# Third buffer for the token rows that are scattered to the expert regions, with their destinations and semaphores

A Trainium2 kernel in raw Bass, reviewed for correctness before it was run.

## The reference

~~~python
import numpy as np
import jax
import jax.numpy as jnp
def _softmax(x, axis=-1):
    return jax.nn.softmax(x, axis=axis)
def _gelu(x):
    return jax.nn.gelu(x, approximate=True)
def _silu(x):
    return jax.nn.silu(x)
def _sigmoid(x):
    return jax.nn.sigmoid(x)
def _layernorm(x, axis=-1, eps=1e-05):
    m = jnp.mean(x, axis=axis, keepdims=True)
    v = jnp.var(x, axis=axis, keepdims=True)
    return (x - m) / jnp.sqrt(v + eps)
def _scatter_add(tgt, idx, src, axis=0):
    return tgt.at[idx].add(src)
def _segment_sum(src, seg, n):
    return jax.ops.segment_sum(src, seg, n)
kernel_name = 'mk_xattn_ffn_d1_seqx_r8_934b3d'
def setup_inputs(seed: int=0):
    np.random.seed(seed)
    _w = jnp.asarray
    def _rec_inputs():
        import jax
        import jax.numpy as jnp
        _rk = jax.random.key(seed)
        x = -0.0002928 + 1 * jax.random.normal(jax.random.fold_in(_rk, 1), (64, 64, 128), jnp.float32)
        _lenS = 64 - jax.random.randint(jax.random.fold_in(_rk, 7), (64,), 0, max(1, 64 // 4) + 1, jnp.int32)
        _lenS2 = 64 - jax.random.randint(jax.random.fold_in(_rk, 8), (64,), 0, max(1, 64 // 4) + 1, jnp.int32)
        _ctx_1024P = jax.random.normal(jax.random.fold_in(_rk, 11), (64, 16, 128), jnp.float32)
        _ctx_1024c = jax.random.dirichlet(jax.random.fold_in(_rk, 511), 0.3 * jnp.ones((16,), jnp.float32), (64, 64))
        _ctx_1024t = jnp.einsum('bsk,bkd->bsd', _ctx_1024c, _ctx_1024P)
        _ctx_1024t = _ctx_1024t * jax.lax.rsqrt(jnp.mean(jnp.square(_ctx_1024t)) + 1e-12) * 0.953939
        ctx_1024 = -1.39393e-06 + 0.999914 * (_ctx_1024t + 0.3 * jax.random.normal(jax.random.fold_in(_rk, 611), (64, 64, 128), jnp.float32))
        return (x, ctx_1024)
    x, ctx_1024 = _rec_inputs()
    def _L0_xattn_setup():
        import jax, jax.numpy as jnp
        import numpy as np
        import math
        D_MODEL = 128
        N_HEADS = 16
        HEAD_DIM = D_MODEL // N_HEADS
        WINDOW = 64
        B, S = (2, 256)
        def _window_mask(seq_len: int, w: int) -> jnp.ndarray:
            idx = jnp.arange(seq_len)
            return jnp.abs(idx[:, None] - idx[None, :]) <= w
        key = jax.random.key(seed)
        ks = jax.random.split(key, 11)
        s = 1.0 / math.sqrt(D_MODEL)
        return {'query': jax.random.normal(ks[0], (B, S, D_MODEL), jnp.float32), 'key': jax.random.normal(ks[1], (B, S, D_MODEL), jnp.float32), 'value': jax.random.normal(ks[2], (B, S, D_MODEL), jnp.float32), 'Wq': jax.random.normal(ks[3], (D_MODEL, D_MODEL), jnp.float32) * s, 'bq': jnp.zeros((D_MODEL,), jnp.float32), 'Wk': jax.random.normal(ks[4], (D_MODEL, D_MODEL), jnp.float32) * s, 'bk': jnp.zeros((D_MODEL,), jnp.float32), 'Wv': jax.random.normal(ks[5], (D_MODEL, D_MODEL), jnp.float32) * s, 'bv': jnp.zeros((D_MODEL,), jnp.float32), 'Wo': jax.random.normal(ks[6], (D_MODEL, D_MODEL), jnp.float32) * s, 'bo': jnp.zeros((D_MODEL,), jnp.float32)}
    _L0_xattn_all = _L0_xattn_setup()
    _L0_xattn_in = {k: v for k, v in _L0_xattn_all.items() if k in ('Wq', 'bq', 'Wk', 'bk', 'Wv', 'bv', 'Wo', 'bo')}
    del _L0_xattn_all
    def _L0_ffn_setup():
        import jax, jax.numpy as jnp
        import numpy as np
        D_MODEL = 128
        EXPERT_DIM = 256
        N_EXPERTS = 8
        LN_EPS = 1e-05
        def _bit_quant(W):
            scale = jnp.clip(jnp.mean(jnp.abs(W), axis=-1, keepdims=True), 1e-05, None)
            w_q = jnp.clip(jnp.round(W / scale), -1.0, 1.0) * scale
            return W + jax.lax.stop_gradient(w_q - W)
        key = jax.random.key(seed)
        ks = jax.random.split(key, 7)
        x = jax.random.normal(ks[0], (4, 256, D_MODEL), dtype=jnp.float32)
        shared_w1 = jax.random.normal(ks[1], (EXPERT_DIM, D_MODEL), dtype=jnp.float32) / np.sqrt(EXPERT_DIM)
        shared_w2 = jax.random.normal(ks[2], (D_MODEL, EXPERT_DIM), dtype=jnp.float32) / np.sqrt(D_MODEL)
        expert_w1 = jax.random.normal(ks[3], (N_EXPERTS, EXPERT_DIM, D_MODEL), dtype=jnp.float32) / np.sqrt(EXPERT_DIM)
        expert_w2 = jax.random.normal(ks[4], (N_EXPERTS, D_MODEL, EXPERT_DIM), dtype=jnp.float32) / np.sqrt(D_MODEL)
        router_w = 0.02 * jax.random.normal(ks[5], (N_EXPERTS, D_MODEL), dtype=jnp.float32)
        ln_gamma = jnp.ones((D_MODEL,), dtype=jnp.float32)
        ln_beta = jnp.zeros((D_MODEL,), dtype=jnp.float32)
        return {'x': x, 'shared_w1': shared_w1, 'shared_w2': shared_w2, 'expert_w1': expert_w1, 'expert_w2': expert_w2, 'router_w': router_w, 'ln_gamma': ln_gamma, 'ln_beta': ln_beta}
    _L0_ffn_all = _L0_ffn_setup()
    _L0_ffn_in = {k: v for k, v in _L0_ffn_all.items() if k in ('shared_w1', 'shared_w2', 'expert_w1', 'expert_w2', 'router_w', 'ln_gamma', 'ln_beta')}
    del _L0_ffn_all
    return {'x': x, 'ctx_1024': ctx_1024, 'L0_xattn_Wq': _L0_xattn_in['Wq'], 'L0_xattn_bq': _L0_xattn_in['bq'], 'L0_xattn_Wk': _L0_xattn_in['Wk'], 'L0_xattn_bk': _L0_xattn_in['bk'], 'L0_xattn_Wv': _L0_xattn_in['Wv'], 'L0_xattn_bv': _L0_xattn_in['bv'], 'L0_xattn_Wo': _L0_xattn_in['Wo'], 'L0_xattn_bo': _L0_xattn_in['bo'], 'L0_ffn_shared_w1': _L0_ffn_in['shared_w1'], 'L0_ffn_shared_w2': _L0_ffn_in['shared_w2'], 'L0_ffn_expert_w1': _L0_ffn_in['expert_w1'], 'L0_ffn_expert_w2': _L0_ffn_in['expert_w2'], 'L0_ffn_router_w': _L0_ffn_in['router_w'], 'L0_ffn_ln_gamma': _L0_ffn_in['ln_gamma'], 'L0_ffn_ln_beta': _L0_ffn_in['ln_beta']}
def reference(x, ctx_1024, L0_xattn_Wq, L0_xattn_bq, L0_xattn_Wk, L0_xattn_bk, L0_xattn_Wv, L0_xattn_bv, L0_xattn_Wo, L0_xattn_bo, L0_ffn_shared_w1, L0_ffn_shared_w2, L0_ffn_expert_w1, L0_ffn_expert_w2, L0_ffn_router_w, L0_ffn_ln_gamma, L0_ffn_ln_beta):
    import jax
    import jax.numpy as jnp
    def _L0_xattn_ref(query, key, value, Wq, bq, Wk, bk, Wv, bv, Wo, bo):
        import jax, jax.numpy as jnp
        import numpy as np
        import math
        D_MODEL = 128
        N_HEADS = 16
        HEAD_DIM = D_MODEL // N_HEADS
        WINDOW = 64
        B, S = (2, 256)
        def _window_mask(seq_len: int, w: int) -> jnp.ndarray:
            idx = jnp.arange(seq_len)
            return jnp.abs(idx[:, None] - idx[None, :]) <= w
        b, s, _ = query.shape
        Q = (query @ Wq.T + bq).reshape(b, s, N_HEADS, HEAD_DIM).transpose(0, 2, 1, 3)
        K = (key @ Wk.T + bk).reshape(b, s, N_HEADS, HEAD_DIM).transpose(0, 2, 1, 3)
        V = (value @ Wv.T + bv).reshape(b, s, N_HEADS, HEAD_DIM).transpose(0, 2, 1, 3)
        scale = 1.0 / math.sqrt(HEAD_DIM)
        scores = jnp.einsum('bhqd,bhkd->bhqk', Q, K) * scale
        mask = _window_mask(s, WINDOW)
        scores = jnp.where(mask[None, None], scores, jnp.float32(-jnp.inf))
        attn = jax.nn.softmax(scores, axis=-1)
        out = jnp.einsum('bhqk,bhkd->bhqd', attn, V)
        out = out.transpose(0, 2, 1, 3).reshape(b, s, D_MODEL)
        return out @ Wo.T + bo
    def _L0_ffn_ref(x, shared_w1, shared_w2, expert_w1, expert_w2, router_w, ln_gamma, ln_beta):
        import jax, jax.numpy as jnp
        import numpy as np
        D_MODEL = 128
        EXPERT_DIM = 256
        N_EXPERTS = 8
        LN_EPS = 1e-05
        def _bit_quant(W):
            scale = jnp.clip(jnp.mean(jnp.abs(W), axis=-1, keepdims=True), 1e-05, None)
            w_q = jnp.clip(jnp.round(W / scale), -1.0, 1.0) * scale
            return W + jax.lax.stop_gradient(w_q - W)
        mu = jnp.mean(x, axis=-1, keepdims=True)
        var = jnp.mean(jnp.square(x - mu), axis=-1, keepdims=True)
        h = (x - mu) / jnp.sqrt(var + LN_EPS) * ln_gamma + ln_beta
        sw1, sw2 = (_bit_quant(shared_w1), _bit_quant(shared_w2))
        shared_out = jax.nn.silu(jnp.einsum('btd,fd->btf', h, sw1)) @ sw2.T
        probs = jax.nn.softmax(h @ router_w.T, axis=-1)
        top_prob = jnp.max(probs, axis=-1)
        top_idx = jnp.argmax(probs, axis=-1)
        ew1, ew2 = (_bit_quant(expert_w1), _bit_quant(expert_w2))
        h1 = jax.nn.silu(jnp.einsum('btd,efd->ebtf', h, ew1))
        eo = jnp.einsum('ebtf,edf->ebtd', h1, ew2)
        gate = jax.nn.one_hot(top_idx, N_EXPERTS, dtype=h.dtype) * top_prob[..., None]
        routed_out = jnp.einsum('ebtd,bte->btd', eo, gate)
        return shared_out + routed_out
    x = x + _L0_xattn_ref(_layernorm(x, axis=-1), ctx_1024, ctx_1024, L0_xattn_Wq, L0_xattn_bq, L0_xattn_Wk, L0_xattn_bk, L0_xattn_Wv, L0_xattn_bv, L0_xattn_Wo, L0_xattn_bo)
    x = x + _L0_ffn_ref(_layernorm(x, axis=-1), L0_ffn_shared_w1, L0_ffn_shared_w2, L0_ffn_expert_w1, L0_ffn_expert_w2, L0_ffn_router_w, L0_ffn_ln_gamma, L0_ffn_ln_beta)
    return x
_drawn_inputs = setup_inputs
def setup_inputs(seed=0):
    import zlib
    import numpy as np
    out = dict(_drawn_inputs(seed))
    spreads = {'L0_xattn_bq': (0.0, 0.341),
     'L0_xattn_bk': (0.0, 0.8),
     'L0_xattn_bv': (0.0, 0.1),
     'L0_xattn_bo': (0.0, 0.1),
     'L0_ffn_ln_gamma': (1.0, 0.2),
     'L0_ffn_ln_beta': (0.0, 0.336)}
    factors = {}
    for name, (base, spread) in spreads.items():
        noise = np.random.default_rng([zlib.crc32(name.encode()), seed]).standard_normal(out[name].shape)
        drawn = base * np.exp(spread * noise) if base else spread * noise
        out[name] = jnp.asarray(drawn.astype(out[name].dtype))
    for name, factor in factors.items():
        out[name] = (out[name] * factor).astype(out[name].dtype)
    return out
~~~

## The kernel before

This version passed the check below.

Parts that the change does not touch are left out, as marked.

~~~python
from contextlib import ExitStack
import concourse.bass as bass
from concourse import mybir
ALU = mybir.AluOpType
ACT = mybir.ActivationFunctionType
X = mybir.AxisListType.X
F32 = mybir.dt.float32
F16 = mybir.dt.float16
BF16 = mybir.dt.bfloat16
I32 = mybir.dt.int32
P = 128
D = 128
S = 64
HEADS, HD = 16, 8
QUADS = HEADS // 4
TILE = 128
CH = 256
NB = CH // S
EXPERTS = 8
FE = 256
BLOCKS = EXPERTS + 1
LN_EPS = 1e-5
VW = HD + 1
LNE = 4.1588830833596715
ROW = 2 * D + 4
GATE, TOKEN = 2 * D, 2 * D + 1
def block_program(nc, x_in, ctx_in, wts_in, ffn_in, out):
    TOKENS = out.shape[0]
    NCH = TOKENS // CH
    NT = TOKENS // TILE
    LATER_SLOTS = NT - 1
    SLOTS = EXPERTS + LATER_SLOTS
    STEPS = -(-SLOTS // 2)
    FIXED = EXPERTS // 2
    ROWBUFS = 6
    NOWHERE = float(2 * TOKENS)
    SCALE = float(HD) ** -0.5
    SLOTS3 = 3
    qk_dram = nc.dram_tensor("qk_terms", (SLOTS3, 2, 4, P, CH), F16).ap()
    by_expert = nc.dram_tensor("rows_by_expert", (EXPERTS * TOKENS, ROW), F32).ap()
    with ExitStack() as stack:
        def sb(name, shape, dt=F32):
            return stack.enter_context(nc.sbuf_tensor(name, shape, dt))
        def sem(name):
            return stack.enter_context(nc.semaphore(name))
        ident = sb("ident", [P, P])
        identb = sb("identb", [P, P], BF16)
        wts = sb("wts", [P, WTS])
        wT = wts[:, 0:3 * P].rearrange("p (i c) -> p i c", i=3)
        woT = wts[:, 3 * P:4 * P]
        bo_row = wts[:, 4 * P:5 * P]
        rwT = wts[:, 5 * P:5 * P + EXPERTS]
        b_col = wts[:, 5 * P + 8:5 * P + 10]
        bv_col = wts[:, 5 * P + 10:5 * P + 11]
# ... lines 55 to 66 left out
        t2 = sb("t2", [P, BLOCKS, 2, D])
        zeros = sb("zeros", [P, ROW])
        lne = sb("lne", [P, 1])
        warm = sb("warm", [P, 1])
        x_all = sb("x_all", [P, NCH, 2, D])
        c_t = sb("c_t", [P, NCH, CH])
        x_res = sb("x_res", [P, 2, 2, D])
        stats = sb("stats", [P, 2, 6])
        mv = sb("mv", [P, 2, 2, 2])
# ... lines 76 to 82 left out
        qk_hl = sb("qk_hl", [P, 2, 2, 2, CH], F16)
        q_t = sb("q_t", [P, SLOTS3, QUADS, CH], F16)
        k_t = sb("k_t", [P, SLOTS3, QUADS, NB, 4, S], F16)
        v_t = sb("v_t", [P, 2, NB, 2 * QUADS, 2, VW])
        negmax = sb("negmax", [P, 2, P], BF16)
        negmaxT = sb("negmaxT", [P, 2, P], BF16)
        sel = sb("sel", [P, HEADS // 2, 2, S], BF16)
        e_t = sb("e_t", [P, 2, 2, 4, 2, S])
        rden = sb("rden", [P, HEADS])
        attn = sb("attn", [P, 2, 2, HEADS, HD])
        attnT = sb("attnT", [P, CH])
        stats2 = sb("stats2", [P, 2, 6])
        mv2 = sb("mv2", [P, 2, 2])
        w2var = sb("w2var", [P, 2])
        rstd2 = sb("rstd2", [P, 2])
        rows = sb("rows", [P, 2, 2, ROW])
        hT32 = sb("hT32", [P, CH])
        top = sb("top", [P, 2])
        shifted = sb("shifted", [P, 2, EXPERTS])
        is_top = sb("is_top", [P, 2, EXPERTS])
        first = sb("first", [P, 2])
        onehot_b = sb("onehot_b", [P, 2, EXPERTS], BF16)
        expo = sb("expo", [P, 2, EXPERTS])
        expsum = sb("expsum", [P, 2])
        seen = sb("seen", [P, EXPERTS], BF16)
        seen2 = sb("seen2", [P, EXPERTS], BF16)
        pos8m = sb("pos8m", [P, 2, EXPERTS])
        dest = sb("dest", [P, 2, 2], I32)
        before = sb("before", [P, P], BF16)
        ones_b = sb("ones_b", [P, P], BF16)
        rank8 = sb("rank8", [P, EXPERTS])
        region8 = sb("region8", [P, EXPERTS])
        thr = sb("thr", [P, EXPERTS, NT - 1])
        tri8 = sb("tri8", [P, EXPERTS, EXPERTS])
        slot_no = sb("slot_no", [P, LATER_SLOTS])
        part_no = sb("part_no", [P, 1])
        cnt = sb("cnt", [P, EXPERTS])
        over = sb("over", [P, EXPERTS, NT - 1])
        tiles8 = sb("tiles8", [P, EXPERTS])
        prod8 = sb("prod8", [P, EXPERTS, EXPERTS])
        upto8 = sb("upto8", [P, EXPERTS])
        next8 = sb("next8", [P, EXPERTS])
        sl_ge = sb("sl_ge", [P, LATER_SLOTS, EXPERTS])
# ... lines 126 to 139 left out
        sl_base = sb("sl_base", [P, LATER_SLOTS])
        tab = sb("tab", [1, 2, LATER_SLOTS], I32)
        in_rows = sb("in_rows", [P, ROWBUFS, 2, ROW])
        h32 = sb("h32", [P, 2, CH])
        h_hi = sb("h_hi", [P, 2, CH], F16)
# ... lines 145 to 148 left out
        o_idx_f = sb("o_idx_f", [P, 2])
        o_idx = sb("o_idx", [P, 2, 2], I32)
        banks = [stack.enter_context(nc.psum_tensor(f"bank{i}", [P, 512], F32)) for i in range(8)]
        A = banks[0:2]
        ST = banks[2:4]
        AV = banks[4]
        M0, M1, M2 = banks[5:8]
        XT = (banks[0], banks[7])
        F1 = ((banks[1], banks[2]), (banks[3], banks[4]))
        YY = (banks[5], banks[6])
        wts_loaded = sem("wts_loaded")
        ffn_w_loaded = [sem(f"ffn_w_loaded{i}") for i in range(BLOCKS)]
        x_loaded = [sem(f"x_loaded{i}") for i in range(7)]
        c_loaded = [sem(f"c_loaded{i}") for i in range(7)]
        q_stored = [sem(f"q_stored{i}") for i in range(SLOTS3)]
        k_stored = [sem(f"k_stored{i}") for i in range(SLOTS3)]
        terms_loaded = [sem(f"terms_loaded{i}") for i in range(SLOTS3)]
        region_cleared = sem("region_cleared")
        scattered = [sem("scattered0"), sem("scattered1")]
        rows_loaded = [sem("rows_loaded0"), sem("rows_loaded1")]
        rows_free = sem("rows_free")
        out_stored = [sem("out_stored0"), sem("out_stored1")]
        consts = sem("consts")
        ident_ready = sem("ident_ready")
        zeros_ready = sem("zeros_ready")
        k_zeroed = sem("k_zeroed")
        vconsts = sem("vconsts")
        bv_proj = sem("bv_proj")
        bo_ready = sem("bo_ready")
        w_abs_done = sem("w_abs_done")
        w_rows_done = sem("w_rows_done")
        w2_scaled = sem("w2_scaled")
        w_turned = sem("w_turned")
        weights_done = sem("weights_done")
# ... lines 183 to 214 left out
        pos_done = sem("pos_done")
        dest_done = sem("dest_done")
        row_done = sem("row_done")
        seen_done = sem("seen_done")
        carried = sem("carried")
        chain = sem("chain")
        st_chain = sem("st_chain")
        st2_chain = sem("st2_chain")
        pick_chain = sem("pick_chain")
        gate_chain = sem("gate_chain")
# ... lines 225 to 242 left out
        LATE = NCH + 2
        LATER = {2 * e - 1: e for e in range(1, BLOCKS)}
        def chunks(eng, body):
            for c in range(LATE):
                body(c, c % 2, c)
        def twos(c, r, shift):
            return (c + (shift + 2 - (r + shift) % 2)) * 8
        def uses(c):
# ... lines 251 to 253 left out
        def v_sums(hp):
            return M1[64 * hp:64 * hp + 64, 0:CH].rearrange("p (x d) -> p x d", d=HD)
        def v_part(r, hp, lo=0, hi=HD):
            return v_t[64 * hp:64 * hp + 64, r].rearrange("p b pr hp d -> p hp (b pr) d")[:, hp, :, lo:hi]
        def attn_bank(c):
            return M1 if c < NCH - 1 else ST[0]
        def y_bank(c):
            return M0 if c < NCH - 1 else ST[1]
        def has(j):
            return 0 <= j < NCH
        GROUPS = ((0, 1), (1, 4), (4, 8), (8, 10), (10, 12), (12, 14), (14, NCH))
        def group_of(k):
# ... lines 266 to 268 left out
        def landed(u):
            return sum(16 * len(tiles(w)) for w in range(u % 2, u + 1, 2))
        def steps(body):
            for u in range(STEPS):
# ... lines 273 to 275 left out
        def _(sp):
# ... lines 277 to 327 left out
            def clear_regions():
                for e in range(EXPERTS):
                    sp.dma_start(by_expert[e * TOKENS:e * TOKENS + TILE], zeros[:, :]).then_inc(region_cleared, 16)
            def body(c, r, k):
                if has(k + 3):
                    store_terms(c + 3, 0)
                    store_terms(c + 3, 1)
                if has(k + 2):
                    if k == 0:
                        sp.wait_ge(k_zeroed, 3)
                    load_terms(c + 2)
                if k == 0:
                    clear_regions()
                if k in (1, 3, 5, 7):
                    load_x(3 + k // 2)
                    load_c(3 + k // 2)
                if k % 2 == 0 and k < 2 * BLOCKS - 4:
                    load_ffn_weights(2 + k // 2)
            chunks(sp, body)
            sp.wait_ge(scattered[0], NCH * 16)
            sp.wait_ge(scattered[1], NCH * 16)
            def body(u, m, r):
                if u >= 2:
                    sp.wait_ge(h_turned, u - 1)
                    carry_waits(sp)
                sp.wait_ge(rows_free, u + 1)
                carry_waits(sp)
                if u == FIXED:
                    sp.wait_ge(tab_done, 1)
                for i in tiles(u):
                    if u < FIXED:
                        row = (2 * u + i) * TOKENS
                        rows_of = by_expert[row:row + TILE]
                    else:
                        k = 2 * (u - FIXED) + i
                        row = sp.value_load(tab[0:1, 0, k:k + 1], min_val=0, max_val=EXPERTS * TOKENS - TILE)
                        rows_of = by_expert[bass.ds(row, TILE), :]
                    sp.dma_start(in_rows[:, m, i, :], rows_of).then_inc(rows_loaded[r], 16)
            steps(body)
            for u in (STEPS - 2, STEPS - 1):
                sp.wait_ge(out_stored[u % 2], landed(u))
        @block.gpsimd
        def _(pool):
            n = [0]
# ... lines 372 to 375 left out
            words = lambda a: a.bitcast(F32)
            nc.gpsimd.memset(minus_half[:, :], -0.5)
            then(nc.gpsimd.memset(ident[:, :], 0.0))
            nc.gpsimd.affine_select(out=ident[:, :], in_=ident[:, :], compare_op=ALU.not_equal, fill=1.0,
                                    base=0, pattern=[[-1, P]], channel_multiplier=1).then_inc(ident_ready, 1)
            nc.gpsimd.memset(ones_b[:, :], 1.0)
            nc.gpsimd.memset(words(k_t[:, 0].rearrange("p q b m s -> p (q b m s)")), 0.0).then_inc(k_zeroed, 1)
            def x_scale(c, r, k):
                pool.wait_ge(stats_done, c + 1)
                if k >= 2:
                    pool.wait_ge(xn_ready, c - 1)
                nc.gpsimd.tensor_tensor(rstd[:, r], veps[:, r], minus_half[:, :], ALU.pow).then_inc(rstd_done, 1)
                pool.wait_ge(rstd_done, c * 2 + 1)
                nc.gpsimd.tensor_tensor(nmr[:, r], negmean[:, r], rstd[:, r], ALU.mult).then_inc(rstd_done, 1)
            x_scale(0, 0, 0)
            pool.wait_ge(ident_ready, 1)
            nc.gpsimd.tensor_copy(identb[:, :], ident[:, :])
            nc.gpsimd.memset(before[:, :], 1.0)
            then(nc.gpsimd.memset(words(sel[:].rearrange("p a b s -> p (a b s)")), 0.0))
            x_scale(1, 1, 1)
            pool.wait_ge(xn_ready, 2)
            nc.gpsimd.affine_select(out=sel[:], in_=sel[:], compare_op=ALU.not_equal, fill=1.0, base=0,
                                    pattern=[[-2, HEADS // 2], [-1, 2], [0, S]], channel_multiplier=1)
            nc.gpsimd.affine_select(out=before[:, :], in_=before[:, :], compare_op=ALU.is_gt, fill=0.0,
                                    base=0, pattern=[[1, P]], channel_multiplier=-1)
            x_scale(2, 0, 2)
            pool.wait_ge(xn_ready, 3)
            nc.gpsimd.memset(words(k_t[:, 1].rearrange("p q b m s -> p (q b m s)")), 0.0).then_inc(k_zeroed, 1)
            then(nc.gpsimd.memset(tri8[:], 1.0))
            nc.gpsimd.affine_select(out=tri8[:], in_=tri8[:], compare_op=ALU.is_ge, fill=0.0, base=0,
                                    pattern=[[1, EXPERTS], [-1, EXPERTS]], channel_multiplier=0)
            iotas = ((rank8[:, :], [[-1, EXPERTS]], EXPERTS, 0), (region8[:, :], [[TOKENS, EXPERTS]], 0, 0),
                     (seen[:, :], [[TOKENS // P, EXPERTS]], 0, 0),
                     (thr[:], [[0, EXPERTS], [TILE, NT - 1]], TILE, 0), (slot_no[:, :], [[1, LATER_SLOTS]], 0, 0),
                     (part_no[:, :], [[0, 1]], 0, 1))
            for o, pat, base, cm in iotas:
                last = nc.gpsimd.iota(o, pattern=pat, base=base, channel_multiplier=cm, allow_small_or_imprecise_dtypes=True)
            last.then_inc(consts, 1)
            x_scale(3, 1, 3)
            nc.gpsimd.memset(words(k_t[:, 2].rearrange("p q b m s -> p (q b m s)")), 0.0).then_inc(k_zeroed, 1)
            pool.wait_ge(bo_ready, 1)
            def scale2(c, k):
                pool.wait_ge(st2_chain, c * 4 + 4)
                nc.gpsimd.tensor_scalar(w2var[:, :], mv2[:, :, 1], 1.0 + LN_EPS, LN_EPS * LN_EPS, ALU.mult, ALU.add).then_inc(stats2_done, 1)
                pool.wait_ge(stats2_done, c + 1)
                if k >= 1:
                    pool.wait_ge(n2_done, c * 2)
                nc.gpsimd.tensor_tensor(rstd2[:, :], w2var[:, :], minus_half[:, :], ALU.pow).then_inc(rstd2_done, 1)
            def normalise2(c, r):
                pool.wait_ge(rstd2_done, c + 1)
                for i in range(2):
                    nc.gpsimd.tensor_scalar(rows[:, r, i, 0:D], rows[:, r, i, D:2 * D], mv2[:, i, 0:1], rstd2[:, i:i + 1],
                                            ALU.subtract, ALU.mult).then_inc(n2_done, 1)
            def add_seen(c, k):
                pool.wait_ge(onehot_done, c + 1)
                if k >= 1:
                    pool.wait_ge(seen_done, c)
                nc.gpsimd.tensor_tensor(seen2[:, :], seen[:, :], onehot_b[:, 0, :], ALU.add).then_inc(seen_chain, 1)
                pool.wait_ge(seen_chain, c + 1)
                pool.wait_ge(pos_done, c + 1)
                nc.gpsimd.tensor_tensor(seen[:, :], seen2[:, :], onehot_b[:, 1, :], ALU.add).then_inc(seen_done, 1)
            def number_tokens(c, r, k):
                if k == 0:
                    pool.wait_ge(vconsts, 2)
                if k >= 2:
                    pool.wait_ge(scattered[r], twos(c, r, -2) * 2)
                nc.gpsimd.iota(rows[:, r, :, TOKEN], pattern=[[TILE, 2]], base=c * CH, channel_multiplier=1,
                               allow_small_or_imprecise_dtypes=True).then_inc(token_done, 1)
            def scatter(c, r, k):
                pool.wait_ge(dest_done, c + 1)
                if k == 0:
                    pool.wait_ge(region_cleared, EXPERTS * 16)
                pool.wait_ge(row_done, c + 1)
                pool.wait_ge(n2_done, (c + 1) * 2)
                pool.wait_ge(token_done, c + 1)
                carry_waits(pool)
                for i in range(2):
                    nc.gpsimd.indirect_dma_start(by_expert, bass.IndirectOffsetOnAxis(ap=dest[:, r, i:i + 1], axis=0),
                                                 rows[:, r, i, :], None).then_inc(scattered[r], 16)
            def body(c, r, k):
                if has(k + 4):
                    x_scale(c + 4, r, k + 4)
                if has(k - 2) and k < NCH + 1:
                    add_seen(c - 2, k - 2)
                if has(k - 1):
                    if k >= 3:
                        pool.wait_ge(x2_done, c - 2)
                    nc.gpsimd.tensor_tensor(x_res[:, 1 - r], x_all[:, c - 1], b_row[:, :].unsqueeze(1).to_broadcast([P, 2, D]),
                                            ALU.add).then_inc(res_ready, 1)
                if has(k - 1):
                    scale2(c - 1, k - 1)
                    normalise2(c - 1, 1 - r)
                if has(k - 2):
                    number_tokens(c - 2, r, k - 2)
                    scatter(c - 2, r, k - 2)
            chunks(pool, body)
            def store_rows(u, m, r):
# ... lines 473 to 475 left out
                for i in tiles(u):
                    nc.gpsimd.indirect_dma_start(out, bass.IndirectOffsetOnAxis(ap=o_idx[:, r, i:i + 1], axis=0),
                                                 o_rows[:, r, i, :], None, bounds_check=TOKENS - 1,
                                                 oob_is_err=False).then_inc(out_stored[r], 16)
            pool.sem_inc(rows_free, ROWBUFS)
            steps(store_rows)
        @block.tensor
        def _(pe):
            mm, tr = nc.tensor.matmul, nc.tensor.transpose
            def turn_x(c, r, k):
                pe.wait_ge(xn_ready, c + 1)
                if k >= 5:
                    pe.wait_ge(x2_done, c - 4)
                for i in range(2):
                    last = tr(M0[:, i * P:(i + 1) * P], xn[:, r, i, :], ident[:, :])
                last.then_inc(x_turned, 1)
            def proj_q(c, r):
                pe.wait_ge(xT_ready, c + 1)
                mm(M0[:, 0:CH], wT[:, 0, :], xT[:, r, :], start=True, stop=True).then_inc(q_proj, 1)
            def proj_k(c, k, before_it):
                pe.wait_ge(c_loaded[group_of(k)], 16)
                before_it()
                mm(M1[:, 0:CH], wT[:, 1, :], c_t[:, c], start=True, stop=True).then_inc(k_proj, 1)
            def proj_v(c, before_it):
                before_it()
                for b in range(NB):
                    src = c_t[:, c, b * S:(b + 1) * S]
                    for hp in range(2):
                        last = mm(M1[64 * hp:64 * hp + 64, b * 64:(b + 1) * 64], src, wT[:, 2, 64 * hp:64 * hp + 64], start=True, stop=True,
                                  skip_group_check=True)
                last.then_inc(v_proj, 1)
            def scores_a(T, i, hh):
# ... lines 508 to 511 left out
                for b in range(2):
                    for q in (2 * hh, 2 * hh + 1):
                        t0 = i * TILE + b * S
                        last = mm(A[hh][b * S:(b + 1) * S, (q % 2) * 256:(q % 2 + 1) * 256],
                                  q_t[:, s, q, t0:t0 + S], k_t[:, s, q, 2 * i + b].rearrange("p m s -> p (m s)"), start=True, stop=True,
                                  skip_group_check=True)
                last.then_inc(a_done[hh], 1)
            def turn_negmax(T, i, before_it):
                before_it()
                for hh in range(2):
                    pe.wait_ge(max_done[hh], T + 1)
                tr(M2[:, :].bitcast(BF16)[:, 0:P], negmax[:, i, :], identb[:, :]).then_inc(negmax_turned, 1)
            def scores_st(T, i, hh):
                s = T // 2 % SLOTS3
# ... lines 526 to 528 left out
                for pr in range(4):
# ... lines 530 to 533 left out
                    for b in range(2):
                        t0 = i * TILE + b * S
                        last = mm(ST[hh][:, pr * 128 + b * S:pr * 128 + (b + 1) * S],
                                  k_t[:, s, q, 2 * i + b, m:m + 2, :].rearrange("p m s -> p (m s)"), q_t[:, s, q, t0:t0 + S],
# ... lines 538 to 550 left out
            def turn_attn(c, r, before_it):
                pe.wait_ge(attn_done, (c + 1) * 2)
                before_it()
                carry_waits(pe)
                for i in range(2):
                    last = tr(attn_bank(c)[:, i * P:(i + 1) * P], attn[:, r, i].rearrange("p a b -> p (a b)"), ident[:, :])
                last.then_inc(attn_turned, 1)
            def proj_o(c, before_it):
                pe.wait_ge(attnT_ready, c + 1)
                before_it()
                for i in range(2):
                    last = mm(y_bank(c)[:, i * P:(i + 1) * P], attnT[:, i * P:(i + 1) * P], woT[:, :], start=True, stop=True)
                last.then_inc(y_done, 1)
            def turn_n2(c, r, before_it):
                pe.wait_ge(n2_done, (c + 1) * 2)
                before_it()
                for i in range(2):
                    last = tr(M1[:, i * P:(i + 1) * P], rows[:, r, i, 0:D], ident[:, :])
                last.then_inc(n2_turned, 1)
            def route(c, before_it):
                pe.wait_ge(hT_ready, c + 1)
                before_it()
                for i in range(2):
                    last = mm(M2[:, i * EXPERTS:(i + 1) * EXPERTS], hT32[:, i * TILE:(i + 1) * TILE], rwT[:, :],
                              start=True, stop=True)
                last.then_inc(logits_done, 1)
            def count(c, k, before_it):
                pe.wait_ge(onehot_done, c + 1)
                if k >= 3:
                    pe.wait_ge(seen_done, c)
                before_it()
                mm(M2[:, 0:EXPERTS], before[:, :], onehot_b[:, 0, :], start=True, stop=False)
                mm(M2[:, 0:EXPERTS], ones_b[:, :], seen[:, :], start=False, stop=True)
                mm(M2[:, EXPERTS:2 * EXPERTS], before[:, :], onehot_b[:, 1, :], start=True, stop=False)
                mm(M2[:, EXPERTS:2 * EXPERTS], ones_b[:, :], onehot_b[:, 0, :], start=False, stop=False)
                mm(M2[:, EXPERTS:2 * EXPERTS], ones_b[:, :], seen[:, :], start=False, stop=True).then_inc(pos_done, 1)
            nothing = lambda: None
            def turn_weights(e, bank):
                j = e % 2
                pe.wait_ge(w_rows_done, e + 1)
                pe.wait_ge(w2_scaled, e + 1)
                for n in range(2):
                    tr(bank[:, FE:FE + FE // 2].bitcast(BF16)[:, n * P:(n + 1) * P], w1_rows[:, j, n * P:(n + 1) * P], identb[:, :])
                for n in range(2):
                    last = tr(bank[:, n * D:(n + 1) * D], w2_rows[:, j, n * P:(n + 1) * P], ident[:, :])
                last.then_inc(w_turned, 1)
            def warm_up(times):
# ... lines 598 to 624 left out
            def body(c, r, k):
                if k == NCH:
                    if k - 1 in LATER:
                        pe.wait_ge(weights_done, LATER[k - 1] + 1)
# ... lines 629 to 632 left out
                    turn_attn(c - 1, 1 - r, nothing)
                    route(c - 2, lambda: pe.wait_ge(dest_done, c - 2))
                    proj_o(c - 1, nothing)
                    count(c - 2, k, lambda: pe.wait_ge(shifted_done, c - 1))
                    return
                if k == NCH + 1:
                    turn_n2(c - 2, r, lambda: pe.wait_ge(hT_ready, c - 2))
                    route(c - 2, lambda: pe.wait_ge(dest_done, c - 2))
                    pe.wait_ge(x2_done, c - 2)
                    count(c - 2, k, lambda: pe.wait_ge(shifted_done, c - 1))
# ... lines 643 to 671 left out
                if has(k - 2):
                    route(c - 2, lambda: pe.wait_ge(negmaxT_ready, c * 2 + 1) if has(k)
                          else pe.wait_ge(dest_done, c - 2))
                if has(k):
                    attend(c * 2, r, 0)
# ... lines 677 to 697 left out
                if has(k + 1):
                    turn_negmax(c * 2 + 2, 0, lambda: pe.wait_ge(dest_done, c - 1) if has(k - 2)
                                else pe.wait_ge(negmaxT_ready, c * 2 + 2))
            chunks(pe, body)
# ... lines 702 to 760 left out
        def _(act):
# ... lines 762 to 798 left out
            def k_hi(c, r, k):
# ... lines 800 to 802 left out
                if k >= 2:
                    act.wait_ge(k_stored[(c - 2) % SLOTS3], uses(c - 2) * 2)
                fn(qk_hl[:, r, 1, 0, :], M1[:, 0:CH], ACT.Identity, bias=b_col[:, 1:2]).then_inc(k_hi_done, 1)
            def keep_v(c, r, k):
                act.wait_ge(v_proj, c + 1)
# ... lines 808 to 825 left out
            def keep_hT(c):
                act.wait_ge(n2_turned, c + 1)
                fn(hT32[:, :], M1[:, 0:CH], ACT.Identity, bias=ln_col[:, 1:2], scale=ln_col[:, 0:1]).then_inc(hT_ready, 1)
            lne_col = lne[:, 0:1]
            act.wait_ge(zeros_ready, 1)
# ... lines 831 to 900 left out
            def scale_of(e, c):
                return s1[:, 2 * e + 2 + c:2 * e + 3 + c] if isinstance(e, int) else s1[:, bass.ds(e * 2 + (2 + c), 1)]
            def silus(u, r, experts):
                w = len(tiles(u)) * TILE
                act.wait_ge(f1_done, u * 2 + 1)
                if u >= 2:
# ... lines 907 to 911 left out
                for i, e in enumerate(experts):
                    for c in range(2):
                        last = fn(g32[:, r, 1, c, i * TILE:(i + 1) * TILE], F1[r][1][:, c * CH + i * TILE:c * CH + (i + 1) * TILE],
                                  ACT.Silu, scale=scale_of(e, c))
                last.then_inc(g32_done, 1)
# ... lines 917 to 925 left out
        def _(dve):
# ... lines 927 to 934 left out
            v.memset(lne[:, :], LNE)
            v.memset(rows[:, :, :, 2 * D:ROW], 0.0)
            v.memset(negmax[:], 0.0)
            then(v.memset(v_t[:], 0.0))
# ... lines 939 to 942 left out
            def x_moments(c, r, k):
                dve.wait_ge(x_loaded[group_of(k)], 16)
                for i in range(2):
                    v.bn_stats(stats[:, i, :], x_all[:, c, i, :]).then_inc(st_chain, 1)
            def x_aggregate(c, r, k):
                if k >= 2:
# ... lines 949 to 953 left out
            def x_eps(c, r):
                dve.wait_ge(st_chain, c * 4 + 4)
                v.tensor_scalar(negmean[:, r], mv[:, r, :, 0], -1.0, None, ALU.mult)
                v.tensor_scalar(veps[:, r], mv[:, r, :, 1], LN_EPS, None, ALU.add).then_inc(stats_done, 1)
            def x_stats(c, r, k):
                x_moments(c, r, k)
                x_aggregate(c, r, k)
                x_eps(c, r)
            def q_lo(c, r):
                dve.wait_ge(q_hi_done, c + 1)
                v.scalar_tensor_tensor(qk_hl[:, r, 0, 1, :], M0[:, 0:CH], b_col[:, 0:1], qk_hl[:, r, 0, 0, :],
                                       ALU.add, ALU.subtract).then_inc(q_lo_done, 1)
            def k_lo(c, r):
                dve.wait_ge(k_hi_done, c + 1)
                v.scalar_tensor_tensor(qk_hl[:, r, 1, 1, :], M1[:, 0:CH], b_col[:, 1:2], qk_hl[:, r, 1, 0, :],
                                       ALU.add, ALU.subtract).then_inc(k_lo_done, 1)
            def maxima(T, i, k, hh):
                dve.wait_ge(a_done[hh], T + 1)
                if k >= 1:
                    dve.wait_ge(negmax_turned, T - 1)
                v.tensor_reduce(negmax[:, i, 8 * hh:8 * hh + 8], A[hh][:, :].rearrange("p (a b) -> p a b", b=S),
                                X, ALU.max, negate=True).then_inc(max_done[hh], 1)
            av = AV[:, 0:HEADS * VW].rearrange("p (h d) -> p h d", d=VW)
            def denominators(T):
                dve.wait_ge(av_done, T + 1)
                v.reciprocal(rden[:, :], av[:, :, HD]).then_inc(rden_done, 1)
            def divide(T, r, i):
                dve.wait_ge(rden_done, T + 1)
                v.tensor_tensor(attn[:, r, i], av[:, :, 0:HD], rden[:, :].unsqueeze(2).to_broadcast([P, HEADS, HD]),
                                ALU.mult).then_inc(attn_done, 1)
            def residual(c, r, k):
                dve.wait_ge(y_done, c + 1)
                dve.wait_ge(res_ready, c + 1)
                if k >= 2:
                    dve.wait_ge(scattered[r], twos(c, r, -2) * 2)
                v.tensor_tensor(rows[:, r, :, D:2 * D], y_bank(c)[:, 0:CH].rearrange("p (a b) -> p a b", a=2), x_res[:, r],
                                ALU.add).then_inc(x2_done, 1)
            def moments2(c, r):
                dve.wait_ge(x2_done, c + 1)
                for i in range(2):
                    v.bn_stats(stats2[:, i, :], rows[:, r, i, D:2 * D]).then_inc(st2_chain, 1)
            def aggregate2(c, k):
                if k >= 1:
                    dve.wait_ge(n2_done, c * 2)
                for i in range(2):
                    dve.wait_ge(st2_chain, c * 4 + 1 + i)
                    carry_waits(dve)
                    v.bn_aggr(mv2[:, i, :], stats2[:, i, :]).then_inc(st2_chain, 1)
            lg = M2[:, 0:2 * EXPERTS].rearrange("p (a b) -> p a b", a=2)
            wide = lambda a: a.unsqueeze(2).to_broadcast([P, 2, EXPERTS])
            def pick_top(c):
                dve.wait_ge(logits_done, c + 1)
                v.tensor_reduce(top[:, :], lg, X, ALU.max).then_inc(pick_chain, 1)
            def pick_shift(c, k):
                dve.wait_ge(pick_chain, c * 3 + 1)
                if k >= 1:
# ... lines 1010 to 1013 left out
                v.scalar_tensor_tensor(is_top[:], shifted[:], 0.0, rank8[:, :].unsqueeze(1).to_broadcast([P, 2, EXPERTS]),
                                       ALU.is_equal, ALU.mult).then_inc(pick_chain, 1)
            def pick_first(c):
                dve.wait_ge(pick_chain, c * 3 + 2)
                v.tensor_reduce(first[:, :], is_top[:], X, ALU.max).then_inc(pick_chain, 1)
            def pick_onehot(c, k):
                dve.wait_ge(pick_chain, c * 3 + 3)
                if k >= 1:
                    dve.wait_ge(seen_done, c)
                v.tensor_tensor(onehot_b[:], is_top[:], wide(first[:, :]), ALU.is_equal).then_inc(onehot_done, 1)
            def gate_sum(c):
                dve.wait_ge(expo_done, c + 1)
                v.tensor_reduce(expsum[:, :], expo[:], X, ALU.add).then_inc(gate_chain, 1)
            def gate(c, r):
                dve.wait_ge(gate_chain, c + 1)
                v.reciprocal(rows[:, r, :, GATE], expsum[:, :]).then_inc(row_done, 1)
            def place_pick(c):
                dve.wait_ge(pos_done, c + 1)
                v.tensor_tensor(pos8m[:], M2[:, 0:2 * EXPERTS].rearrange("p (a b) -> p a b", a=2), onehot_b[:],
                                ALU.mult).then_inc(place_chain, 1)
            def place_rows(c, r):
                dve.wait_ge(place_chain, c + 1)
                with nc.allow_low_precision(reason="whole numbers below 2 ** 24"):
                    v.tensor_reduce(dest[:, r, :], pos8m[:], X, ALU.add).then_inc(dest_done, 1)
            def quantise(e):
                j = e % 2
                dve.wait_ge(w_abs_done, e + 1)
                if e >= 2:
                    dve.wait_ge(w_turned, e - 1)
                v.tensor_scalar(s1[:, 2 * e:2 * e + 2], w_sum[:, j, 0:2], 0.5 / D, 1e-5, ALU.mult, ALU.max)
                v.tensor_scalar(s2[:, j:j + 1], w_sum[:, j, 2:3], 0.5 / FE, 1e-5, ALU.mult, ALU.max).then_inc(chain, 1)
                n[0] += 1
                dve.wait_ge(chain, n[0])
                for c in range(2):
                    v.scalar_tensor_tensor(w1_rows[:, j, c * P:(c + 1) * P], w_abs[:, j, 0, c * P:(c + 1) * P], s1[:, 2 * e + c:2 * e + c + 1],
                                           w_sign[:, j, 0, c * P:(c + 1) * P], ALU.is_gt, ALU.mult)
                v.scalar_tensor_tensor(w2_signs[:, j, :], w_abs[:, j, 1, :], s2[:, j:j + 1], w_sign[:, j, 1, :],
                                       ALU.is_gt, ALU.mult).then_inc(w_rows_done, 1)
            def normalise(c, r, k):
# ... lines 1053 to 1068 left out
            dve.wait_ge(bv_proj, 1)
            v.tensor_tensor(b_row[:, :], M2[:, 0:D], bo_row[:, :], ALU.add).then_inc(bo_ready, 1)
            q_lo(1, 1)
            normalise(2, 0, 2)
# ... lines 1073 to 1078 left out
            def body(c, r, k):
                if k == NCH:
                    denominators(c * 2 - 1)
                    dve.wait_ge(attn_turned, c - 2)
# ... lines 1083 to 1095 left out
                    return
                if k == NCH + 1:
                    pick_top(c - 2)
                    pick_shift(c - 2, k - 2)
# ... lines 1100 to 1193 left out
            def finish_rows(u, m, r):
# ... lines 1195 to 1203 left out
                v.scalar_tensor_tensor(o_idx_f[:, 0:w], in_rows[:, m, 0:w, TOKEN], -NOWHERE, valid[:, 2 * u:2 * u + w],
                                       ALU.add, ALU.mult).then_inc(o_chain, 1)
                dve.wait_ge(part_done, u + 1)
                if u >= 2:
                    dve.wait_ge(out_stored[r], landed(u - 2))
                v.tensor_tensor(o_rows[:, r, 0:w], YY[r][:, 0:w * D].rearrange("p (a b) -> p a b", a=w), o_part[:, 0:w],
                                ALU.add).then_inc(o_done, 1)
                dve.wait_ge(o_chain, u + 1)
                v.tensor_scalar(o_idx[:, r, 0:w], o_idx_f[:, 0:w], NOWHERE, None, ALU.add).then_inc(parts_done, 1)
            def body(u, m, r):
                if u + 1 < STEPS:
# ... lines 1215 to 1221 left out
WTS = 5 * P + 13
def kernel(**inputs):
# ... lines 1224 to 1244 left out
    args = [nc.dram_tensor(name, value.shape, mybir.dt.from_np(value.dtype), kind="ExternalInput").ap() for name, value in arrays.items()]
    args.append(nc.dram_tensor("out", (shape[0] * shape[1], shape[2]), F32, kind="ExternalOutput").ap())
# ... lines 1247 to 1250 left out
~~~

## The change

Each chunk's rows (normalised activations, residual, gate and token number) go by indirect DMA to expert-ordered DRAM. The vector engine had to wait for the scatter of two chunks earlier before it could write the next residual. The change gives `rows` and `dest` three slots instead of two and one `scattered` semaphore per slot. A slot is then reused only after the scatter of three chunks earlier has landed, so the DMA latency stays off the residual path.

~~~diff
--- before.py
+++ after.py
@@ -35,8 +35,9 @@
     ROWBUFS = 6
     NOWHERE = float(2 * TOKENS)
     SCALE = float(HD) ** -0.5
     SLOTS3 = 3
+    ROWS3 = 3
     qk_dram = nc.dram_tensor("qk_terms", (SLOTS3, 2, 4, P, CH), F16).ap()
     by_expert = nc.dram_tensor("rows_by_expert", (EXPERTS * TOKENS, ROW), F32).ap()
     with ExitStack() as stack:
         def sb(name, shape, dt=F32):
@@ -94,9 +95,9 @@
         stats2 = sb("stats2", [P, 2, 6])
         mv2 = sb("mv2", [P, 2, 2])
         w2var = sb("w2var", [P, 2])
         rstd2 = sb("rstd2", [P, 2])
-        rows = sb("rows", [P, 2, 2, ROW])
+        rows = sb("rows", [P, ROWS3, 2, ROW])
         hT32 = sb("hT32", [P, CH])
         top = sb("top", [P, 2])
         shifted = sb("shifted", [P, 2, EXPERTS])
         is_top = sb("is_top", [P, 2, EXPERTS])
@@ -106,9 +107,9 @@
         expsum = sb("expsum", [P, 2])
         seen = sb("seen", [P, EXPERTS], BF16)
         seen2 = sb("seen2", [P, EXPERTS], BF16)
         pos8m = sb("pos8m", [P, 2, EXPERTS])
-        dest = sb("dest", [P, 2, 2], I32)
+        dest = sb("dest", [P, ROWS3, 2], I32)
         before = sb("before", [P, P], BF16)
         ones_b = sb("ones_b", [P, P], BF16)
         rank8 = sb("rank8", [P, EXPERTS])
         region8 = sb("region8", [P, EXPERTS])
@@ -163,9 +164,9 @@
         q_stored = [sem(f"q_stored{i}") for i in range(SLOTS3)]
         k_stored = [sem(f"k_stored{i}") for i in range(SLOTS3)]
         terms_loaded = [sem(f"terms_loaded{i}") for i in range(SLOTS3)]
         region_cleared = sem("region_cleared")
-        scattered = [sem("scattered0"), sem("scattered1")]
+        scattered = [sem(f"scattered{i}") for i in range(ROWS3)]
         rows_loaded = [sem("rows_loaded0"), sem("rows_loaded1")]
         rows_free = sem("rows_free")
         out_stored = [sem("out_stored0"), sem("out_stored1")]
         consts = sem("consts")
@@ -343,10 +344,10 @@
                     load_c(3 + k // 2)
                 if k % 2 == 0 and k < 2 * BLOCKS - 4:
                     load_ffn_weights(2 + k // 2)
             chunks(sp, body)
-            sp.wait_ge(scattered[0], NCH * 16)
-            sp.wait_ge(scattered[1], NCH * 16)
+            for i in range(ROWS3):
+                sp.wait_ge(scattered[i], len(range(i, NCH, ROWS3)) * 32)
             def body(u, m, r):
                 if u >= 2:
                     sp.wait_ge(h_turned, u - 1)
                     carry_waits(sp)
@@ -423,9 +424,9 @@
                 nc.gpsimd.tensor_tensor(rstd2[:, :], w2var[:, :], minus_half[:, :], ALU.pow).then_inc(rstd2_done, 1)
             def normalise2(c, r):
                 pool.wait_ge(rstd2_done, c + 1)
                 for i in range(2):
-                    nc.gpsimd.tensor_scalar(rows[:, r, i, 0:D], rows[:, r, i, D:2 * D], mv2[:, i, 0:1], rstd2[:, i:i + 1],
+                    nc.gpsimd.tensor_scalar(rows[:, c % ROWS3, i, 0:D], rows[:, c % ROWS3, i, D:2 * D], mv2[:, i, 0:1], rstd2[:, i:i + 1],
                                             ALU.subtract, ALU.mult).then_inc(n2_done, 1)
             def add_seen(c, k):
                 pool.wait_ge(onehot_done, c + 1)
                 if k >= 1:
@@ -436,11 +437,11 @@
                 nc.gpsimd.tensor_tensor(seen[:, :], seen2[:, :], onehot_b[:, 1, :], ALU.add).then_inc(seen_done, 1)
             def number_tokens(c, r, k):
                 if k == 0:
                     pool.wait_ge(vconsts, 2)
-                if k >= 2:
-                    pool.wait_ge(scattered[r], twos(c, r, -2) * 2)
-                nc.gpsimd.iota(rows[:, r, :, TOKEN], pattern=[[TILE, 2]], base=c * CH, channel_multiplier=1,
+                if k >= ROWS3:
+                    pool.wait_ge(scattered[c % ROWS3], c // ROWS3 * 32)
+                nc.gpsimd.iota(rows[:, c % ROWS3, :, TOKEN], pattern=[[TILE, 2]], base=c * CH, channel_multiplier=1,
                                allow_small_or_imprecise_dtypes=True).then_inc(token_done, 1)
             def scatter(c, r, k):
                 pool.wait_ge(dest_done, c + 1)
                 if k == 0:
@@ -449,10 +450,10 @@
                 pool.wait_ge(n2_done, (c + 1) * 2)
                 pool.wait_ge(token_done, c + 1)
                 carry_waits(pool)
                 for i in range(2):
-                    nc.gpsimd.indirect_dma_start(by_expert, bass.IndirectOffsetOnAxis(ap=dest[:, r, i:i + 1], axis=0),
-                                                 rows[:, r, i, :], None).then_inc(scattered[r], 16)
+                    nc.gpsimd.indirect_dma_start(by_expert, bass.IndirectOffsetOnAxis(ap=dest[:, c % ROWS3, i:i + 1], axis=0),
+                                                 rows[:, c % ROWS3, i, :], None).then_inc(scattered[c % ROWS3], 16)
             def body(c, r, k):
                 if has(k + 4):
                     x_scale(c + 4, r, k + 4)
                 if has(k - 2) and k < NCH + 1:
@@ -564,9 +565,9 @@
             def turn_n2(c, r, before_it):
                 pe.wait_ge(n2_done, (c + 1) * 2)
                 before_it()
                 for i in range(2):
-                    last = tr(M1[:, i * P:(i + 1) * P], rows[:, r, i, 0:D], ident[:, :])
+                    last = tr(M1[:, i * P:(i + 1) * P], rows[:, c % ROWS3, i, 0:D], ident[:, :])
                 last.then_inc(n2_turned, 1)
             def route(c, before_it):
                 pe.wait_ge(hT_ready, c + 1)
                 before_it()
@@ -983,16 +984,16 @@
                                 ALU.mult).then_inc(attn_done, 1)
             def residual(c, r, k):
                 dve.wait_ge(y_done, c + 1)
                 dve.wait_ge(res_ready, c + 1)
-                if k >= 2:
-                    dve.wait_ge(scattered[r], twos(c, r, -2) * 2)
-                v.tensor_tensor(rows[:, r, :, D:2 * D], y_bank(c)[:, 0:CH].rearrange("p (a b) -> p a b", a=2), x_res[:, r],
+                if k >= ROWS3:
+                    dve.wait_ge(scattered[c % ROWS3], c // ROWS3 * 32)
+                v.tensor_tensor(rows[:, c % ROWS3, :, D:2 * D], y_bank(c)[:, 0:CH].rearrange("p (a b) -> p a b", a=2), x_res[:, r],
                                 ALU.add).then_inc(x2_done, 1)
             def moments2(c, r):
                 dve.wait_ge(x2_done, c + 1)
                 for i in range(2):
-                    v.bn_stats(stats2[:, i, :], rows[:, r, i, D:2 * D]).then_inc(st2_chain, 1)
+                    v.bn_stats(stats2[:, i, :], rows[:, c % ROWS3, i, D:2 * D]).then_inc(st2_chain, 1)
             def aggregate2(c, k):
                 if k >= 1:
                     dve.wait_ge(n2_done, c * 2)
                 for i in range(2):
@@ -1025,17 +1026,17 @@
                 dve.wait_ge(expo_done, c + 1)
                 v.tensor_reduce(expsum[:, :], expo[:], X, ALU.add).then_inc(gate_chain, 1)
             def gate(c, r):
                 dve.wait_ge(gate_chain, c + 1)
-                v.reciprocal(rows[:, r, :, GATE], expsum[:, :]).then_inc(row_done, 1)
+                v.reciprocal(rows[:, c % ROWS3, :, GATE], expsum[:, :]).then_inc(row_done, 1)
             def place_pick(c):
                 dve.wait_ge(pos_done, c + 1)
                 v.tensor_tensor(pos8m[:], M2[:, 0:2 * EXPERTS].rearrange("p (a b) -> p a b", a=2), onehot_b[:],
                                 ALU.mult).then_inc(place_chain, 1)
             def place_rows(c, r):
                 dve.wait_ge(place_chain, c + 1)
                 with nc.allow_low_precision(reason="whole numbers below 2 ** 24"):
-                    v.tensor_reduce(dest[:, r, :], pos8m[:], X, ALU.add).then_inc(dest_done, 1)
+                    v.tensor_reduce(dest[:, c % ROWS3, :], pos8m[:], X, ALU.add).then_inc(dest_done, 1)
             def quantise(e):
                 j = e % 2
                 dve.wait_ge(w_abs_done, e + 1)
                 if e >= 2:
~~~

## The check

The check is the build for the chip, then a run in the instruction-level simulator with its race detector on. The run must end, and the outputs must be finite and agree with the reference within bounds. The ways it can end:

A. it passes
B. a data race: two accesses to the same memory (SBUF, PSUM or DRAM) that nothing orders, a PSUM bank conflict among them
C. a semaphore race: a wait that different increments can meet, or an increment or clear that is not ordered with a wait and can change what the wait sees
D. deadlock or hang: instructions wait on each other for ever, whether the build finds the cycle, the simulator stops, or the run times out
E. NaN or inf turns up in an output or on the way
F. wrong values: finite, but they differ from the reference by more than the check allows
G. a read of memory that was never written or still holds another tile's data, or an access out of bounds
H. the build refuses the kernel: no space, an operand or instruction that the hardware rules do not allow, or a check of the builder such as low-precision accumulation
I. the chip stops the program with an error

## The review, before the run

The sizes are TOKENS = 4096, CH = 256 and NCH = 16. `chunks` is a Python loop with `c == k`, so `c % ROWS3` is a constant. Every changed helper already uses `c` as the true chunk number (`y_done, c + 1`, `gate_chain, c + 1`, `place_chain, c + 1`), so writer and reader agree on the slot.

**Scatter counts.** Each chunk issues two indirect DMAs of 16, which is 32 per chunk on `scattered[c % 3]`.
- Before reuse, the earlier chunks on the slot number `c // 3`. The wait `c // ROWS3 * 32` gives 32 for chunk 3, 128 for chunk 14 and 160 for chunk 15.
- Chunks 0 to 2 need no wait and get none (`k >= ROWS3`).
- At the end SP waits for 6·32 = 192, 5·32 = 160 and 160. Chunks 0, 3, …, 15 are six; the other two slots have five each.
- Scatter c is issued only after `number_tokens(c)` has waited for the slot's earlier total, and after residual c through `n2_done`. No later increment can therefore satisfy an earlier wait.

**`rows`, columns D:2D.** `residual(c)` writes them after the `scattered` wait. The scatter of c-3 came after `normalise2(c-3)`, so that reader is covered too.

**`rows`, columns 0:D.** Pool's `normalise2(c)` follows `st2_chain, c * 4 + 4`, which DVE raises after `residual(c)` and hence after that wait. PE's `turn_n2(c-3)` precedes `proj_o(c)`, whose `y_done` DVE has seen. The reuse distance only grew.

**`rows`, GATE and TOKEN.** `gate(c)` runs on DVE after `residual(c)`. `number_tokens` has its own wait. The memset `rows[:, :, :, 2 * D:ROW]` covers the new slot and the two padding columns. Pool orders itself after that memset with `vconsts, 2` at its first chunk, so chunk 2 is safe.

**`dest`.** `place_rows(c)` has no direct wait on the DMA that reads the old offsets. Its protection is the DVE wait in `residual(c)`. With `dest` still at two slots, the looser wait would have left chunk c-2's offsets exposed. The change widens it to `[P, ROWS3, 2]`, and both sides index by `c % ROWS3`.

**Orders lost with the older wait.** DVE used to learn of Pool's progress through scatter c-2. It still waits `res_ready, c + 1`. Pool signals that in trip c+1, after trip c in which it issued scatter c-2. The single-buffered items keep explicit waits: `mv2` and `rstd2` on `n2_done`, and `onehot_b` on `seen_done`; `x_res`, which has two slots, keeps its wait on `x2_done`. The DMA's completion additionally showed only that its reads of `rows` and `dest` and its write to `by_expert` were done.

**DRAM.** Scatters of neighbouring chunks could already overlap. Positions are unique per token, so a third chunk in flight adds no overlapping destination. The first scatter still waits for `region_cleared`. SP waits on all three totals, and a `carry_waits(sp)` follows before its first load from `by_expert`.

**Deadlock.** Residual c now needs scatter c-3, issued one Pool trip earlier than the scatter it needed before. This is strictly looser, so it adds no cycle. In the tail, residual 15 needs chunks 0 to 12 of its slot, and those are issued by trip 14.

**Space.** `rows` grows by 2·260·4 = 2080 bytes per partition and `dest` by 8. The visible large buffers (`k_t` about 24 KiB, `x_all` and `c_t` 16 KiB each, `in_rows` about 12 KiB) leave room under the roughly 208 KiB usable that the Trainium skill's "SBUF — State Buffer" gives. One more semaphore is small against the 256 on the core, of which some are reserved.

**Numerics and shapes.** The arithmetic is unchanged and slice ranks are the same.

The least trust belongs to the omitted lines: a remaining `rows[:, r]`, `dest[:, r]` or `scattered[r]` there would read the wrong slot or wait for a wrong count. All the producers and consumers that the dataflow needs are visible and converted. Next comes `dest`, which is guarded only indirectly, though the guard holds.

A 91%, B 3%, C 1%, D 2%, E 0.5%, F 1%, G 0.5%, H 1%, I 0%.

Forecast: A.

## The result

The version passed the check. It also gave the right result on a Trainium2 chip.

## An earlier try

An earlier version of this change failed with a data race:

~~~text
RaceCondition: Single-core race (core 0)
WRITE(dest) without proper synchronization with prior op READ(dest) that updates scattered0 to 16, but this WRITE only waited on scattered0 >= 0.
Prior Instruction I-1018 :  PL DMACopy out=[dt.float32@rows_by_expert_set:[[260, 32768], [1, 260]]] in=[dt.float32@rows_set:[[1560, 128], [1, 260]], dt.int32@dest_set:[[4, 128], [1, 1]], R[Pool_last_index_1016]] queue=qPoolDynamic mode=Copy oob_is_err=True cce_op=AluOpType.bypass single_packet=False ant_dge_precooked=False  update:S[scattered0]+=16
Current Instruction I-8089 : DVE TensorReduce wait:S[place_chain]>=3 out=[dt.int32@dest_set:[[4, 128], [1, 2]]] in=[dt.float32@pos8m_set:[[16, 128], [8, 2], [1, 8]]] op=AluOpType.add axis=AxisListType.X  update:S[dest_done]++1
~~~

From that version to this one:

~~~diff
--- before.py
+++ after.py
@@ -102,19 +102,19 @@
         shifted = sb("shifted", [P, 2, EXPERTS])
         is_top = sb("is_top", [P, 2, EXPERTS])
         first = sb("first", [P, 2])
         onehot_b = sb("onehot_b", [P, 2, EXPERTS], BF16)
         expo = sb("expo", [P, 2, EXPERTS])
         expsum = sb("expsum", [P, 2])
         seen = sb("seen", [P, EXPERTS], BF16)
         seen2 = sb("seen2", [P, EXPERTS], BF16)
         pos8m = sb("pos8m", [P, 2, EXPERTS])
-        dest = sb("dest", [P, 2, 2], I32)
+        dest = sb("dest", [P, ROWS3, 2], I32)
         before = sb("before", [P, P], BF16)
         ones_b = sb("ones_b", [P, P], BF16)
         rank8 = sb("rank8", [P, EXPERTS])
         region8 = sb("region8", [P, EXPERTS])
         thr = sb("thr", [P, EXPERTS, NT - 1])
         tri8 = sb("tri8", [P, EXPERTS, EXPERTS])
         slot_no = sb("slot_no", [P, LATER_SLOTS])
         part_no = sb("part_no", [P, 1])
         cnt = sb("cnt", [P, EXPERTS])
@@ -445,19 +445,19 @@
             def scatter(c, r, k):
                 pool.wait_ge(dest_done, c + 1)
                 if k == 0:
                     pool.wait_ge(region_cleared, EXPERTS * 16)
                 pool.wait_ge(row_done, c + 1)
                 pool.wait_ge(n2_done, (c + 1) * 2)
                 pool.wait_ge(token_done, c + 1)
                 carry_waits(pool)
                 for i in range(2):
-                    nc.gpsimd.indirect_dma_start(by_expert, bass.IndirectOffsetOnAxis(ap=dest[:, r, i:i + 1], axis=0),
+                    nc.gpsimd.indirect_dma_start(by_expert, bass.IndirectOffsetOnAxis(ap=dest[:, c % ROWS3, i:i + 1], axis=0),
                                                  rows[:, c % ROWS3, i, :], None).then_inc(scattered[c % ROWS3], 16)
             def body(c, r, k):
                 if has(k + 4):
                     x_scale(c + 4, r, k + 4)
                 if has(k - 2) and k < NCH + 1:
                     add_seen(c - 2, k - 2)
                 if has(k - 1):
                     if k >= 3:
                         pool.wait_ge(x2_done, c - 2)
@@ -1029,19 +1029,19 @@
                 dve.wait_ge(gate_chain, c + 1)
                 v.reciprocal(rows[:, c % ROWS3, :, GATE], expsum[:, :]).then_inc(row_done, 1)
             def place_pick(c):
                 dve.wait_ge(pos_done, c + 1)
                 v.tensor_tensor(pos8m[:], M2[:, 0:2 * EXPERTS].rearrange("p (a b) -> p a b", a=2), onehot_b[:],
                                 ALU.mult).then_inc(place_chain, 1)
             def place_rows(c, r):
                 dve.wait_ge(place_chain, c + 1)
                 with nc.allow_low_precision(reason="whole numbers below 2 ** 24"):
-                    v.tensor_reduce(dest[:, r, :], pos8m[:], X, ALU.add).then_inc(dest_done, 1)
+                    v.tensor_reduce(dest[:, c % ROWS3, :], pos8m[:], X, ALU.add).then_inc(dest_done, 1)
             def quantise(e):
                 j = e % 2
                 dve.wait_ge(w_abs_done, e + 1)
                 if e >= 2:
                     dve.wait_ge(w_turned, e - 1)
                 v.tensor_scalar(s1[:, 2 * e:2 * e + 2], w_sum[:, j, 0:2], 0.5 / D, 1e-5, ALU.mult, ALU.max)
                 v.tensor_scalar(s2[:, j:j + 1], w_sum[:, j, 2:3], 0.5 / FE, 1e-5, ALU.mult, ALU.max).then_inc(chain, 1)
                 n[0] += 1
                 dve.wait_ge(chain, n[0])
~~~

## Which parts matter

Each of these was run through the same check:

- the change without its part at lines 110 to 167 (from `dest = sb("dest", [P, 2, 2], I32)`) of the kernel before: was refused by the build ("IndexError: list index out of range /   line 1248, in kernel: block_program(nc, *args) /   line 276, in block_program: @block.sync")
- the change without its part at lines 440 to 454 (from `if k >= 2:`) of the kernel before: failed with a data race ("RaceCondition: Single-core race (core 0) / WRITE(rows) without proper synchronization with prior op READ(rows) that updates scattered0 to 48, but this WRITE only waited on scattered0 >= 32. The prior op is SDMA packets on SWDGE queue 0 (qPoolDynamic) engines 0,1,2,3,4,5,6,7,8,9,10,11,12,13,14,15 (#4 on engine 0). / Prior Instruction I-1085 :  PL DMACopy out=[dt.float32@rows_by_expert_set:[[260, 32768], [1, 260]]] in=[dt.float32@rows_set:[[1560, 128], [1, 260]], dt.int32@dest_set:[[6, 128], [1, 1]], R[Pool_last_index_1083]] queue=qPoolDynamic mode=Copy oo")
- the change without its part at lines 994 to 1037 (from `v.bn_stats(stats2[:, i, :], rows[:, r, i, D:2 * D]).then_inc(st2_chain`) of the kernel before: failed with a data race ("RaceCondition: Single-core race (core 0) / WRITE(rows) without proper synchronization with prior op READ(rows) that updates scattered0 to 16, but this WRITE only waited on scattered0 >= 0. The prior op is SDMA packets on SWDGE queue 0 (qPoolDynamic) engines 0,1,2,3,4,5,6,7,8,9,10,11,12,13,14,15 (#0 on engine 0). / Prior Instruction I-1018 :  PL DMACopy out=[dt.float32@rows_by_expert_set:[[260, 32768], [1, 260]]] in=[dt.float32@rows_set:[[1560, 128], [1, 260]], dt.int32@dest_set:[[6, 128], [1, 1]], R[Pool_last_index_1016]] queue=qPoolDynamic mode=Copy oob")

## Why

The riskiest place is `dest`, because its writer has no wait of its own on the DMA that reads it. `place_rows(c)` waits only on `place_chain, c + 1`. Its order against the scatter comes from `dve.wait_ge(scattered[c % ROWS3], c // ROWS3 * 32)` in `residual(c)`, earlier on the same engine. The chain from that residual through `x2_done`, `n2_done`, `logits_done` and `pos_done` to `place_chain` puts it before `place_rows(c)`.

The earlier try decides this point. There `rows` and the semaphores had three slots, while `dest` stayed at `[P, 2, 2]` and was indexed by `r`. The failing write waits `place_chain` at 3, which is `c + 1` for c = 2, and 2 % 2 is slot 0. The prior read raises `scattered0` to 16, which is the first of chunk 0's two DMAs.

In the kernel before, `residual(2)` waited for `twos(2, 0, -2) * 2` = 32 on `scattered[0]`, and that covered `dest` as well. With the wait loosened to three chunks, chunk 2 waits for nothing, so the tool reports `this WRITE only waited on scattered0 >= 0`. With `dest` at three slots, slot 0 is next written for chunk 3, after `residual(3)` has waited for 32.

**Vector-engine writes to `rows`.** `residual(c)` waits first, and `gate(c)` follows it. The run without the part from `moments2` to `place_rows` failed with `WRITE(rows)` against a read that raises `scattered0` to 16, after a wait of 0. The only write to `rows` in that part is `gate`. With `r`, `gate(2)` falls on slot 0, which chunk 0's scatter may still be reading. The current instruction is cut off, so naming `gate(2)` is an inference from the code.

**Scatter and its semaphore.** The run without the part that holds `number_tokens` and `scatter` put scatters back on `r`. Chunks 0 and 2 then share `scattered0`, and its third DMA raises it to 48, which is chunk 2's first. A writer that counts by three slots waits for 32 only, as the message says. In the version checked, chunk 3 is the second on slot 0 and 32 is the whole of what chunk 0 issued.

**Semaphore list.** The run without the part at lines 110 to 167 was refused with `IndexError: list index out of range`, since a third semaphore was indexed and two existed. That part also holds `dest`, so the run says nothing about `dest` alone.

**Counts before the expert phase.** SP waits for `len(range(i, NCH, ROWS3)) * 32`, that is 192, 160 and 160. Leaving `NCH * 16` = 256 on `scattered[0]` would have asked for more than the 192 that ever arrive, and SP would have hung (not run).

**Columns 0:D.** `normalise2(c)` must follow `turn_n2(c - 3)`. Scatter c-3 waits for `dest_done`, which depends through `count`, `route` and `hT_ready` on `n2_turned`. The completed scatter therefore already proves that the read is over.

The evidence does not separate the lines inside a part left out. The changes to `normalise2`, `turn_n2`, `residual` and the SP waits were not left out in any run shown. Whether Pool's own wait in `number_tokens` is needed, given that `normalise2(c)` already follows `residual(c)`, was not run. No timing is shown, so any gain is open.

## On a chip

This version gave the right result on a Trainium2 chip, so what stays open is other timings of the DMAs in flight, and speed, for which nothing is shown. The Trainium skill's page "DMA: Bandwidth & Descriptors" says that only the full semaphore count means that all the data has landed. The code waits for the full total of both DMAs of every earlier chunk on the slot.

## The review in hindsight

The forecast was right, and the step that decided it was the one on `dest`: "Its protection is the DVE wait in `residual(c)`. With `dest` still at two slots, the looser wait would have left chunk c-2's offsets exposed." The earlier try failed in just that way, at `place_rows` for chunk 2. The review reached it by asking which accesses the old wait had covered besides the buffer it stands next to. The semaphore counts of 32, 128 and 160 and the SP totals were worked out with numbers and hold.

One argument was weaker than it needed to be. For columns 0:D the review said that PE's `turn_n2(c-3)` "precedes `proj_o(c)`", although the ordinary trips of the PE body are among the lines left out. A chain in the printed code closes the point without them. `scatter` waits for `dest_done`, which depends through `pos_done`, `onehot_done`, `logits_done` and `hT_ready` on `n2_turned`, so the scatter wait covers that read as well. The conclusion is unchanged.

## What to carry to other kernels

When a buffer gets more slots and its reuse wait is loosened to match, list every other buffer that the same in-flight DMA reads, an index list included. One of them may have been protected only by the old, tighter wait, as `dest` was. Change the slot index at every writer, reader and semaphore together, and recompute each wait as the total of all earlier increments on that slot; the runs with one part left as it was before raced or did not build.
